# A change to a kernel

A Trainium2 kernel in raw Bass. Each change is traced through the code before it is run; then its result is given, and at the end why.

## The reference

~~~python
import numpy as np
import jax
import jax.numpy as jnp
def _softmax(x, axis=-1):
    return jax.nn.softmax(x, axis=axis)
def _gelu(x):
    return jax.nn.gelu(x, approximate=True)
def _silu(x):
    return jax.nn.silu(x)
def _sigmoid(x):
    return jax.nn.sigmoid(x)
def _layernorm(x, axis=-1, eps=1e-05):
    m = jnp.mean(x, axis=axis, keepdims=True)
    v = jnp.var(x, axis=axis, keepdims=True)
    return (x - m) / jnp.sqrt(v + eps)
def _scatter_add(tgt, idx, src, axis=0):
    return tgt.at[idx].add(src)
def _segment_sum(src, seg, n):
    return jax.ops.segment_sum(src, seg, n)
kernel_name = 'mk_macaron_d1_jaxref_r4_7a5e9a'
def setup_inputs(seed: int=0):
    np.random.seed(seed)
    _w = jnp.asarray
    def _L0_attn_setup():
        import jax, jax.numpy as jnp
        import numpy as np
        DIM = 256
        NUM_HEADS = 16
        DIM_HEAD = DIM // NUM_HEADS
        def _softmax(logits, axis=-1):
            logits = logits - jnp.max(logits, axis=axis, keepdims=True)
            e = jnp.exp(logits)
            return e / jnp.sum(e, axis=axis, keepdims=True)
        key = jax.random.key(seed)
        kx, kq, kk, kv, ko = jax.random.split(key, 5)
        s = 1.0 / np.sqrt(DIM)
        return {'x': jax.random.normal(kx, (4, 512, DIM), dtype=jnp.float32), 'Wq': jax.random.uniform(kq, (DIM, DIM), jnp.float32, -s, s), 'Wk': jax.random.uniform(kk, (DIM, DIM), jnp.float32, -s, s), 'Wv': jax.random.uniform(kv, (DIM, DIM), jnp.float32, -s, s), 'Wo': jax.random.uniform(ko, (DIM, DIM), jnp.float32, -s, s)}
    _L0_attn_in = _L0_attn_setup()
    def _L0_ffn_setup():
        import jax, jax.numpy as jnp
        import numpy as np
        BLOCK = 16
        _GRID = jnp.array([0.0, 0.5, 1.0, 1.5, 2.0, 3.0, 4.0, 6.0], dtype=jnp.float32)
        _MID = jnp.array([0.25, 0.75, 1.25, 1.75, 2.5, 3.5, 5.0], dtype=jnp.float32)
        def fp4_quant_dequant(x):
            shape = x.shape
            xb = x.reshape(shape[:-1] + (shape[-1] // BLOCK, BLOCK))
            scale = jnp.max(jnp.abs(xb), axis=-1, keepdims=True) / 6.0
            scale = jnp.maximum(scale, jnp.float32(1e-12))
            xn = xb / scale
            idx = jnp.searchsorted(_MID, jnp.abs(xn))
            q = _GRID[idx] * jnp.sign(xn) * scale
            return q.reshape(shape)
        def fp4_linear(x, w):
            xq = fp4_quant_dequant(x)
            wq = fp4_quant_dequant(w)
            return jnp.einsum('bsk,nk->bsn', xq, wq)
        key = jax.random.key(seed)
        k1, k2, k3, k4 = jax.random.split(key, 4)
        H, I = (256, 704)
        x = jax.random.normal(k1, (4, 1024, H), dtype=jnp.float32)
        w_gate = jax.random.normal(k2, (I, H), dtype=jnp.float32) * 0.02
        w_up = jax.random.normal(k3, (I, H), dtype=jnp.float32) * 0.02
        w_down = jax.random.normal(k4, (H, I), dtype=jnp.float32) * 0.02
        return {'x': x, 'w_gate': w_gate, 'w_up': w_up, 'w_down': w_down}
    _L0_ffn_in = _L0_ffn_setup()
    _d = {'L0_attn_x': _L0_attn_in['x'], 'L0_attn_Wq': _L0_attn_in['Wq'], 'L0_attn_Wk': _L0_attn_in['Wk'], 'L0_attn_Wv': _L0_attn_in['Wv'], 'L0_attn_Wo': _L0_attn_in['Wo'], 'L0_ffn_w_gate': _L0_ffn_in['w_gate'], 'L0_ffn_w_up': _L0_ffn_in['w_up'], 'L0_ffn_w_down': _L0_ffn_in['w_down']}
    _x0 = _d['L0_attn_x']
    _d['L0_attn_x'] = jax.random.normal(jax.random.fold_in(jax.random.key(seed), 1), (8, 1024, 256), dtype=_x0.dtype)
    del _x0
    return _d
def reference(L0_attn_x, L0_attn_Wq, L0_attn_Wk, L0_attn_Wv, L0_attn_Wo, L0_ffn_w_gate, L0_ffn_w_up, L0_ffn_w_down):
    def _L0_attn_ref(x, Wq, Wk, Wv, Wo):
        import jax, jax.numpy as jnp
        import numpy as np
        DIM = 256
        NUM_HEADS = 16
        DIM_HEAD = DIM // NUM_HEADS
        def _softmax(logits, axis=-1):
            logits = logits - jnp.max(logits, axis=axis, keepdims=True)
            e = jnp.exp(logits)
            return e / jnp.sum(e, axis=axis, keepdims=True)
        B, T, D = x.shape
        H, Dh = (NUM_HEADS, DIM_HEAD)
        q = (x @ Wq.T).reshape(B, T, H, Dh).transpose(0, 2, 1, 3)
        k = (x @ Wk.T).reshape(B, T, H, Dh).transpose(0, 2, 1, 3)
        v = (x @ Wv.T).reshape(B, T, H, Dh).transpose(0, 2, 1, 3)
        scale = Dh ** (-0.5)
        logits = jnp.einsum('bhqd,bhkd->bhqk', q, k) * scale
        causal_mask = jnp.triu(jnp.ones((T, T), dtype=bool), k=1)
        neg = -jnp.finfo(logits.dtype).max
        logits = jnp.where(causal_mask, neg, logits)
        attn = _softmax(logits, axis=-1)
        out = jnp.einsum('bhqk,bhkd->bhqd', attn, v)
        out = out.transpose(0, 2, 1, 3).reshape(B, T, D)
        return out @ Wo.T
    def _L0_ffn_ref(x, w_gate, w_up, w_down):
        import jax, jax.numpy as jnp
        import numpy as np
        BLOCK = 16
        _GRID = jnp.array([0.0, 0.5, 1.0, 1.5, 2.0, 3.0, 4.0, 6.0], dtype=jnp.float32)
        _MID = jnp.array([0.25, 0.75, 1.25, 1.75, 2.5, 3.5, 5.0], dtype=jnp.float32)
        def fp4_quant_dequant(x):
            shape = x.shape
            xb = x.reshape(shape[:-1] + (shape[-1] // BLOCK, BLOCK))
            scale = jnp.max(jnp.abs(xb), axis=-1, keepdims=True) / 6.0
            scale = jnp.maximum(scale, jnp.float32(1e-12))
            xn = xb / scale
            idx = jnp.searchsorted(_MID, jnp.abs(xn))
            q = _GRID[idx] * jnp.sign(xn) * scale
            return q.reshape(shape)
        def fp4_linear(x, w):
            xq = fp4_quant_dequant(x)
            wq = fp4_quant_dequant(w)
            return jnp.einsum('bsk,nk->bsn', xq, wq)
        gate = fp4_linear(x, w_gate)
        y = fp4_linear(x, w_up)
        h = jax.nn.silu(gate) * y
        return fp4_linear(h, w_down)
    x = L0_attn_x
    x = x + 0.5 * _L0_ffn_ref(_layernorm(x, axis=-1), L0_ffn_w_gate, L0_ffn_w_up, L0_ffn_w_down)
    x = x + _L0_attn_ref(_layernorm(x, axis=-1), L0_attn_Wq, L0_attn_Wk, L0_attn_Wv, L0_attn_Wo)
    x = x + 0.5 * _L0_ffn_ref(_layernorm(x, axis=-1), L0_ffn_w_gate, L0_ffn_w_up, L0_ffn_w_down)
    return x
_drawn_inputs = setup_inputs
def setup_inputs(seed=0):
    import zlib
    import numpy as np
    out = dict(_drawn_inputs(seed))
    spreads = {}
    factors = {'L0_attn_Wq': 5.036, 'L0_attn_Wk': 4.892}
    for name, (base, spread) in spreads.items():
        noise = np.random.default_rng([zlib.crc32(name.encode()), seed]).standard_normal(out[name].shape)
        drawn = base * np.exp(spread * noise) if base else spread * noise
        out[name] = jnp.asarray(drawn.astype(out[name].dtype))
    for name, factor in factors.items():
        out[name] = (out[name] * factor).astype(out[name].dtype)
    return out
~~~

## The kernel

This version passes the check below. Parts that the changes do not touch are left out, as marked.

~~~python
import numpy as np
import concourse.bass as bass
from concourse import mybir
from contextlib import ExitStack
F32 = mybir.dt.float32
BF16 = mybir.dt.bfloat16
F32R = mybir.dt.float32r
U32 = mybir.dt.uint32
ALU = mybir.AluOpType
ACT = mybir.ActivationFunctionType
AX = mybir.AxisListType
P = 128
BATCH, SEQ, DIM = 8, 1024, 256
HIDDEN = 704
HEADS, DH = 16, 16
ROWS = BATCH * SEQ
TILES = ROWS // P
SEQ_TILES = SEQ // P
# ... lines 19 to 24 left out
CHUNK = 512
# ... lines 26 to 30 left out
TIE_DOWN = 1.0 + 2.0 ** -22
SCALE_MIN = 1e-12
GROUP = 4
# ... lines 34 to 39 stand in the diff
def flat(ap):
    return ap.rearrange("p o c -> p (o c)")
def blocks(ap):
# ... lines 43 to 47 left out
def build(nc, x_in, wq_in, wk_in, wv_in, wo_in, wg_in, wu_in, wd_in, y_out):
    V, S, G, T = nc.vector, nc.scalar, nc.gpsimd, nc.tensor
    top = ExitStack()
    with top:
        def sem(name):
            return top.enter_context(nc.semaphore(name))
        def sb(ctx, name, shape, dt):
            return ctx.enter_context(nc.sbuf_tensor(name, shape, dt))
        bank = [top.enter_context(nc.psum_tensor(f"bank{i}", [P, CHUNK], F32)) for i in range(4)]
        wide = [top.enter_context(nc.psum_tensor(f"wide{i}", [P, 2, CHUNK], F32)) for i in range(2)]
        xs = sb(top, "xs", [P, TILES, DIM], F32)
        def split_weight(ctx, name, shape):
            return [sb(ctx, f"{name}_{part}", shape, F32R) for part in ("hi", "lo")]
        wguT = split_weight(top, "wguT", [P, KD, 2 * HIDDEN])
        wdT = split_weight(top, "wdT", [P, KH, DIM])
        woT = split_weight(top, "woT", [P, KD, DIM])
# ... lines 64 to 78 stand in the diff
        y_view = y_out.rearrange("b (t p) d -> p (b t) d", p=P)
        x_loaded = [sem(f"x_loaded{i}") for i in range(BATCH)]
        with ExitStack() as ctx:
# ... lines 82 to 84 left out
            WN = KH * DIM
# ... lines 86 to 89 left out
            mm = sb(ctx, "w_magic", [P, WN], F32)
            uu = sb(ctx, "w_u", [P, WN], F32)
            zeroed, consts, w_step, w_ready, w_tp, w_hi, w_lo = (
# ... lines 93 to 112 left out
            with nc.Block() as block:
                @block.sync
                def _(sp):
# ... lines 116 to 125 left out
                    for b in range(BATCH):
                        t = slice(b * SEQ_TILES, (b + 1) * SEQ_TILES)
                        sp.dma_start(xs[:, t, :], x_view[:, t, :]).then_inc(x_loaded[b], 16)
                @block.gpsimd
# ... lines 130 to 153 stand in the diff
                        n = WN if w < 2 else KD * HIDDEN
                        nb = n // BLK
                        wr = raw[w][:, :, :].rearrange("p a b -> p (a b)")
# ... lines 157 to 180 left out
                    for n, (_, src, dst, cols, rows) in enumerate(turns):
                        q, slot = divmod(n, 4)
                        dve.wait_ge(w_hi, min(4 * (q + 1), len(turns)))
                        V.tensor_tensor(dst[1], bank[q % W_BANKS][0:cols, slot * P:slot * P + rows],
# ... lines 185 to 191 stand in the diff
                        else:
                            pe.wait_ge(w_loaded[3], 64)
# ... lines 194 to 200 left out
                def _(act):
                    for n, (_, src, dst, cols, rows) in enumerate(turns):
                        q, slot = divmod(n, 4)
                        act.wait_ge(w_tp, min(4 * (q + 1), len(turns)))
                        S.copy(dst[0], bank[q % W_BANKS][0:cols, slot * P:slot * P + rows]).then_inc(w_hi, 1)
# ... lines 206 to 209 left out
        def feed_forward(phase, store):
            base = phase * TILES
            s = ffn_sem
            AHEAD = 4
            with ExitStack() as ctx:
# ... lines 215 to 252 left out
                with nc.Block() as block:
# ... lines 254 to 277 left out
                                V.bn_stats(stats[:], x_tile(i + 4)).then_inc(s["stats"], 1)
# ... lines 279 to 457 left out
                    if store:
                        @block.sync
                        def _(sp):
                            with sp.Fori(0, TILES // 2) as it:
                                sp.wait_ge(s["resid"], it * 2 + (base + 2))
                                sp.dma_start(y_view[:, bass.ds(it * 2, 2), :],
# ... lines 464 to 470 stand in the diff
            s = qkv_sem
            CT = CHUNK // P
            CHUNKS = ROWS // CHUNK
            with ExitStack() as ctx:
                stats = sb(ctx, "qkv_stats", [P, CT, 6], F32)
                aggr = sb(ctx, "qkv_aggr", [P, CT, 2], F32)
                eps_var = sb(ctx, "qkv_eps_var", [P, CT], F32)
                rstd = sb(ctx, "qkv_rstd", [P, CT], F32)
                z = sb(ctx, "qkv_z", [P, CT, DIM], F32)
# ... lines 480 to 486 stand in the diff
                def done(eng, name, c):
                    if isinstance(c, int) and c < 0:
                        return
                    eng.wait_ge(s[name], c + 1)
# ... lines 491 to 502 left out
                with nc.Block() as block:
                    @block.vector
                    def _(dve):
                        def step(c, par, turn):
# ... lines 507 to 526 left out
                            if ahead:
# ... lines 528 to 533 left out
                                done(dve, "zT_hi", c + 1)
                                for k in range(KD):
# ... lines 536 to 544 stand in the diff
                        def step(c, par, turn):
                            if has(c + 1):
                                done(pool, "aggr", c + 1)
                                G.tensor_tensor(eps_var[:], aggr[:, :, 1:2].rearrange("p t o -> p (t o)"),
                                                eps_tile[:, :], ALU.add).then_inc(s["eps"], 1)
                                done(pool, "eps", c + 1)
                                done(pool, "z", c)
                                G.tensor_tensor(rstd[:], eps_var[:], minus_half[:, 0:CT],
                                                ALU.pow).then_inc(s["rstd"], 1)
                        chunks(pool, step)
                    @block.tensor
                    def _(pe):
                        def step(c, par, turn):
# ... lines 558 to 580 left out
                            if has(c + 1):
                                done(pe, "z", c + 1)
                                done(pe, "zT_lo", c)
                                for t in range(CT):
                                    for k in range(KD):
                                        last = T.transpose(zT_ps[:, k, t * P:(t + 1) * P],
                                                           z[:, t, k * P:(k + 1) * P], ident[:])
                                last.then_inc(s["zT"], 1)
# ... lines 589 to 595 stand in the diff
                                    act.wait_ge(parts_out[par], turn * 64)
                                    act.wait_ge(v_out[par], turn * 16)
                                for j in range(4):
                                    act.wait_ge(s["qk"], c * 4 + (j + 1))
                                    S.copy(parts[:, par, j, 0, :], qk_ps[j][:, :]).then_inc(s["hi"], 1)
                                for j in range(4):
                                    act.wait_ge(s["rest"], c * 4 + (j + 1))
# ... lines 603 to 608 left out
                            if has(c + 1):
# ... lines 610 to 612 left out
                                last.then_inc(s["zT_hi"], 1)
                        chunks(act, step)
                    @block.sync
                    def _(sp):
                        def step(c, par, turn):
# ... lines 618 to 624 stand in the diff
                            for j in range(4):
                                m = (j % 2) * P
                                sp.dma_start(qk_parts[j // 2][:, m:m + P, bass.ds(c * CHUNK, CHUNK)]
                                             .rearrange("a p c -> p a c"), parts[:, par, j, :, :]
                                             ).then_inc(parts_out[par], 16)
                        chunks(sp, step)
                        for par in range(2):
# ... lines 632 to 638 stand in the diff
        ao_stored = [sem(f"ao_stored{r}") for r in range(2)]
        def attention():
            s = att_sem
# ... lines 642 to 655 stand in the diff
                mT = sb(ctx, "mT", [GROUP * SEQ_TILES, 2, P], BF16)
                o_sb = sb(ctx, "o_sb", [P, CHUNK], F32)
                rl = sb(ctx, "rl", [P, 4, GROUP], F32)
                ao = sb(ctx, "ao", [P, 2, 4, GROUP * DH], F32)
                scores = wide
                o_ps, misc_ps, smax_ps = bank[0], bank[1], bank[2:4]
                pairs = (("scoresA", "probsA"), ("scoresB", "probsB"))
                def once(eng, name, n, k):
                    value = n + k
                    if isinstance(value, int) and value <= 0:
                        return
                    eng.wait_ge(s[name], value)
                def groups(eng, group):
                    for g in range(GROUPS):
                        group(0, g, False)
                    with eng.Fori(1, BATCH - 1) as b:
                        for g in range(GROUPS):
# ... lines 673 to 682 stand in the diff
                        def fill(b, g):
                            r = g % RING
# ... lines 685 to 688 left out
                            for part, times in ((0, 3), (1, 2), (2, 1)):
                                for n in range(times):
                                    sp.dma_start(qs[at:at + DH, r, :, :], q[part]).then_inc(stack_loaded[r], 16)
# ... lines 692 to 699 stand in the diff
                            n = b * GROUPS + g
                            once(sp, "m_lo", n, 1)
                            once(sp, "m_hi", n, 1)
                            slot = max_rows[bass.ds(n, 1), :, :].rearrange("o a c -> (o a) c")
                            sp.dma_start(slot.rearrange("a (u q) -> u a q", q=P), mT[:, :, :]
                                         ).then_inc(s["m_stored"], 16)
                            sp.wait_ge(s["m_stored"], n * 16 + 16)
                            sp.dma_start(qs[STACK:STACK_MAX, r, :, :].rearrange("p h t -> p (h t)"), slot
                                         ).then_inc(max_loaded[r], 16)
                        def send_out(b, g, j):
                            n2 = (b * GROUPS + g) * 2 + j
                            once(sp, "ao", n2, 1)
# ... lines 712 to 738 stand in the diff
                        def max_units(b, g, lo, hi):
# ... lines 740 to 790 stand in the diff
                        def turn_out(b, g, j):
                            n = b * GROUPS + g
                            once(pe, "o_sb", n * 2, j + 1)
                            if isinstance(n, int):
                                once(pe, "m_lo", 0, min(n + 2, NG))
                            else:
                                once(pe, "m_lo", n, 2)
                            once(pe, "ao", n * 2, j)
# ... lines 799 to 836 stand in the diff
                            if not (isinstance(n, int) and n == 0):
                                act.wait_ge(s["m_stored"], n * 16)
                            S.copy(mT[:, 0, :], misc_ps[0:GROUP * SEQ_TILES, 0:P]).then_inc(s["m_hi"], 1)
                        def copy_out(b, g, j):
                            n = b * GROUPS + g
# ... lines 842 to 880 stand in the diff
                            once(dve, "mT", n, 0)
                            V.tensor_reduce(row_max[:], part_max[:, :, :, :].rearrange("p h t c -> p (h t) c"),
                                            AX.X, ALU.max).then_inc(s["mx"], 1)
                        def m_lo(b, g):
                            n = b * GROUPS + g
                            once(dve, "m_hi", n, 1)
                            V.tensor_tensor(mT[:, 1, :], misc_ps[0:GROUP * SEQ_TILES, 0:P], mT[:, 0, :],
                                            ALU.subtract).then_inc(s["m_lo"], 1)
                        def divide(b, g, j):
# ... lines 890 to 892 left out
                            V.reciprocal(rl[:, :, :], sums[:, :, :, DH:DH + 1].rearrange("p t h o -> p t (h o)")
                                         ).then_inc(s["rl"], 1)
                            once(dve, "rl", n * 2, j + 1)
                            if not (isinstance(n, int) and n == 0):
                                dve.wait_ge(ao_stored[j], n * 16)
                            V.tensor_tensor(ao[:, j, :, :].rearrange("p t (h d) -> p t h d", h=GROUP),
# ... lines 899 to 921 stand in the diff
            s = out_sem
            CT = CHUNK // P
            CHUNKS = ROWS // CHUNK
            with ExitStack() as ctx:
                a = sb(ctx, "out_a", [P, 2, CT, DIM], F32)
                aT = [sb(ctx, f"out_aT_{part}", [P, 2, KD, CHUNK], F32R) for part in ("hi", "lo")]
# ... lines 928 to 938 left out
                with nc.Block() as block:
                    @block.sync
                    def _(sp):
                        def step(c, par):
                            done(sp, "aT", c - 2)
                            sp.dma_start(a[:, par, :, :], attn_rows[bass.ds(c * CHUNK, CHUNK), :]
                                         .rearrange("(t p) c -> p t c", p=P)).then_inc(a_loaded[par], 16)
                        chunks(sp, step)
# ... lines 947 to 971 left out
                    def _(act):
                        def step(c, par):
                            done(act, "aT", c)
                            done(act, "proj", c - 2)
                            for k in range(KD):
                                last = S.copy(aT[0][:, par, k, :], aT_ps[:, k, :])
                            last.then_inc(s["aT_hi"], 1)
                        chunks(act, step)
                    @block.vector
                    def _(dve):
                        def step(c, par):
                            done(dve, "aT_hi", c)
                            for k in range(KD):
                                last = V.tensor_tensor(aT[1][:, par, k, :], aT_ps[:, k, :],
# ... lines 986 to 988 left out
                            for u in range(2):
                                rows = xs[:, bass.ds(c * CT + 2 * u, 2), :].rearrange("p t c -> p (t c)")
                                last = V.tensor_tensor(rows, proj_ps[:, u, :], rows, ALU.add)
# ... lines 992 to 1017 left out
~~~

## The check

Each version is built for the chip and then run in the instruction-level simulator with its race detector on. The run must end, and the outputs must be finite and agree with the reference within bounds. A version can fail by a data race, a semaphore race, a deadlock, NaN or inf, wrong values, a read of memory that it has not written, or a refusal by the build. The simulator fills memory that was never written with NaN and refuses most reads of bytes that still belong to an earlier tile.

## Change 1, to the kernel above

~~~diff
--- before.py
+++ after.py
@@ -34,6 +34,7 @@
 GROUPS = HEADS // GROUP
 STACK = 6 * DH
 STACK_MAX = STACK + 2
+VCOLS = DH + 1
 VPAD = 32
 RING = 4
 MASKED = -1.0e30
@@ -64,15 +65,14 @@
         ident = sb(top, "ident", [P, P], F32)
         neg_ident = sb(top, "neg_ident", [P, P], F32R)
         ident_bf = sb(top, "ident_bf", [P, P], BF16)
-        mask_qk = sb(top, "mask_qk", [P, P], BF16)
-        mask_kq = sb(top, "mask_kq", [P, P], BF16)
+        mask_qk = sb(top, "mask_qk", [P, GROUP, P], BF16)
         relu_bias = sb(top, "relu_bias", [P, 1], F32)
         minus_half = sb(top, "minus_half", [P, 4], F32)
         eps_tile = sb(top, "eps_tile", [P, 4], F32)
         until_qkv = top.enter_context(ExitStack())
         wqkvT = split_weight(until_qkv, "wqkvT", [P, 3, KD, DIM])
         qk_parts = [nc.dram_tensor(f"{n}_parts", [3, DIM, ROWS], BF16, kind="Internal").ap() for n in "qk"]
-        v_pad = nc.dram_tensor("v_pad", [TILES, P, HEADS, VPAD], F32, kind="Internal").ap()
+        v_ones = nc.dram_tensor("v_ones", [TILES, P, HEADS, VCOLS], F32, kind="Internal").ap()
         max_rows = nc.dram_tensor("max_rows", [BATCH * GROUPS, 2, GROUP * SEQ], BF16, kind="Internal").ap()
         attn_rows = nc.dram_tensor("attn_rows", [ROWS, DIM], F32, kind="Internal").ap()
         x_view = x_in.rearrange("b (t p) d -> p (b t) d", p=P)
@@ -130,24 +130,21 @@
                 def _(pool):
                     G.memset(ident[:], 0.0).then_inc(consts, 1)
                     G.memset(mask_qk[:], 0.0).then_inc(consts, 1)
-                    G.memset(mask_kq[:], 0.0).then_inc(consts, 1)
                     G.memset(relu_bias[:], -MAGIC_FLOOR).then_inc(consts, 1)
                     G.memset(minus_half[:], -0.5).then_inc(consts, 1)
                     G.memset(eps_tile[:], EPS).then_inc(consts, 1)
-                    pool.wait_ge(consts, 6)
+                    pool.wait_ge(consts, 5)
                     G.affine_select(out=ident[:], in_=ident[:], compare_op=ALU.not_equal, fill=1.0, base=0,
                                     pattern=[[-1, P]], channel_multiplier=1).then_inc(consts, 1)
                     G.affine_select(out=mask_qk[:], in_=mask_qk[:], compare_op=ALU.is_ge, fill=MASKED, base=0,
-                                    pattern=[[-1, P]], channel_multiplier=1).then_inc(consts, 1)
-                    G.affine_select(out=mask_kq[:], in_=mask_kq[:], compare_op=ALU.is_ge, fill=MASKED, base=0,
-                                    pattern=[[1, P]], channel_multiplier=-1).then_inc(consts, 1)
-                    pool.wait_ge(consts, 7)
+                                    pattern=[[0, GROUP], [-1, P]], channel_multiplier=1).then_inc(consts, 1)
+                    pool.wait_ge(consts, 6)
                     G.tensor_copy(ident_bf[:], ident[:]).then_inc(consts, 1)
                 @block.vector
                 def _(dve):
                     V.memset(raw[0][:, KH - 1, :], 0.0)
                     V.memset(raw[1][:, KH - 1, :], 0.0).then_inc(zeroed, 1)
-                    dve.wait_ge(consts, 7)
+                    dve.wait_ge(consts, 6)
                     V.tensor_scalar(neg_ident[:], ident[:], -1.0, None, ALU.mult)
                     step = 0
                     for w in range(3):
@@ -185,7 +182,7 @@
                                         dst[0].bitcast(F32), ALU.subtract).then_inc(w_lo, 1)
                 @block.tensor
                 def _(pe):
-                    pe.wait_ge(consts, 10)
+                    pe.wait_ge(consts, 8)
                     for n, (w, src, _, _, _) in enumerate(turns):
                         if w < 3:
                             pe.wait_ge(w_ready, w + 1)
@@ -464,7 +461,7 @@
                                              xs[:, bass.ds(it * 2, 2), :]).then_inc(s["stored"], 16)
                             sp.wait_ge(s["stored"], 16 * (TILES // 2))
         qkv_sem = {n: sem(f"qkv_{n}") for n in
-                   "stats aggr eps rstd z zT zT_hi zT_lo qk hi rest mid lo v v_sb pad".split()}
+                   "stats aggr eps rstd z zT zT_hi zT_lo qk hi rest mid lo v v_sb ones".split()}
         parts_out = [sem(f"qkv_parts_out{i}") for i in range(2)]
         v_out = [sem(f"qkv_v_out{i}") for i in range(2)]
         def project_qkv():
@@ -480,7 +477,7 @@
                 zT = [sb(ctx, f"qkv_zT_{part}", [P, 2, KD, CHUNK], F32R) for part in ("hi", "lo")]
                 parts = sb(ctx, "qkv_parts", [P, 2, 4, 3, CHUNK], BF16)
                 rest = sb(ctx, "qkv_rest", [P, 4, CHUNK], F32)
-                vst = sb(ctx, "qkv_vst", [P, 2, CT, HEADS, VPAD], F32)
+                vst = sb(ctx, "qkv_vst", [P, 2, CT, HEADS, VCOLS], F32)
                 zT_ps = wide[0]
                 qk_ps = bank
                 v_ps = wide[1]
@@ -536,9 +533,7 @@
                                     last = V.tensor_tensor(zT[1][:, 1 - par, k, :], zT_ps[:, k, :],
                                                            zT[0][:, 1 - par, k, :].bitcast(F32), ALU.subtract)
                                 last.then_inc(s["zT_lo"], 1)
-                        V.memset(vst[:, :, :, :, DH:VPAD], 0.0).then_inc(s["pad"], 1)
-                        dve.wait_ge(s["pad"], 1)
-                        V.memset(vst[:, :, :, :, DH:DH + 1], 1.0).then_inc(s["pad"], 1)
+                        V.memset(vst[:, :, :, :, DH:VCOLS], 1.0).then_inc(s["ones"], 1)
                         chunks(dve, step)
                     @block.gpsimd
                     def _(pool):
@@ -589,7 +584,7 @@
                         chunks(pe, step)
                     @block.scalar
                     def _(act):
-                        act.wait_ge(s["pad"], 2)
+                        act.wait_ge(s["ones"], 1)
                         def step(c, par, turn):
                             if has(c):
                                 if not (isinstance(c, int) and c < 2):
@@ -618,7 +613,7 @@
                             if not has(c):
                                 return
                             sp.wait_ge(s["v_sb"], c * 2 + 2)
-                            sp.dma_start(v_pad[bass.ds(c * CT, CT), :, :, :].rearrange("t p h d -> p t (h d)"),
+                            sp.dma_start(v_ones[bass.ds(c * CT, CT), :, :, :].rearrange("t p h d -> p t (h d)"),
                                          vst[:, par, :, :, :].rearrange("p t h d -> p t (h d)")
                                          ).then_inc(v_out[par], 16)
                             sp.wait_ge(s["lo"], c * 4 + 4)
@@ -632,7 +627,7 @@
                             sp.wait_ge(v_out[par], 16 * (CHUNKS // 2))
                             sp.wait_ge(parts_out[par], 64 * (CHUNKS // 2))
         att_sem = {n: sem(f"att_{n}") for n in
-                   ("ones smax reduced mx mT m_hi m_lo m_stored scoresA scoresB probsA probsB pv o_sb oT "
+                   ("cleared smax reduced mx mT m_hi m_lo m_stored scoresA scoresB probsA probsB causal pv o_sb oT "
                     "rl ao filled").split()}
         stack_loaded = [sem(f"stack_loaded{r}") for r in range(RING)]
         max_loaded = [sem(f"max_loaded{r}") for r in range(RING)]
@@ -642,14 +637,22 @@
             NG = BATCH * GROUPS
             STEPS = [(0, t) for t in range(4)] + [(1, t) for t in range(8)]
             NS = len(STEPS)
-            UNITS = [(h, t, c) for h in range(GROUP) for t in range(SEQ_TILES) for c in range(1 + t // 4)]
+            widths = [CHUNK - max(0, t - 4 * j) * P for j, t in STEPS]
+            DIAG = [i for i, (j, t) in enumerate(STEPS) if t >= 4 * j]
+            UNITS = []
+            for t in range(SEQ_TILES):
+                for c in range(1 + t // 4):
+                    w = min(CHUNK, (t + 1) * P - c * CHUNK)
+                    per = CHUNK // w
+                    UNITS += [(h, per, t, c, w) for h in range(0, GROUP, per)]
             NU = len(UNITS)
-            PER_STEP = NU // NS
-            LOADS = 6 + 1
+            BEFORE = [round(NU * sum(widths[:i]) / sum(widths)) for i in range(NS + 1)]
+            SLOTS = {1: (0, 1, 0, 0, 0), 2: (1, 0, 0, 1, 0), 3: (1, 0, 1, 0, 1), 4: (1, 1, 0, 1, 1), 5: (1, 1, 1, 1, 1)}
+            LOADS = 6 + 6 + 1
             with ExitStack() as ctx:
                 qs = sb(ctx, "q_stack", [P, RING, GROUP, SEQ], BF16)
                 ks = sb(ctx, "k_stack", [P, RING, GROUP, SEQ], BF16)
-                vs = sb(ctx, "v_group", [P, RING, SEQ_TILES, GROUP, VPAD], F32)
+                vs = sb(ctx, "v_group", [P, RING, SEQ_TILES, GROUP, VCOLS], F32)
                 probs = sb(ctx, "probs", [P, 2, 2, 2, CHUNK], F32)
                 part_max = sb(ctx, "part_max", [P, GROUP, SEQ_TILES, 2], F32)
                 row_max = sb(ctx, "row_max", [P, GROUP * SEQ_TILES], F32)
@@ -673,10 +676,15 @@
                             group(b, g, False)
                     for g in range(GROUPS):
                         group(BATCH - 1, g, True)
+                LAST = (BATCH - 1, GROUPS - 1)
                 def later(b, g, ahead, last):
                     if last and g + ahead >= GROUPS:
                         return None
                     return b + (g + ahead) // GROUPS, (g + ahead) % GROUPS
+                def before(b, g):
+                    if g:
+                        return b, g - 1
+                    return None if isinstance(b, int) and b == 0 else (b - 1, GROUPS - 1)
                 with nc.Block() as block:
                     @block.sync
                     def _(sp):
@@ -692,8 +700,8 @@
                                     sp.dma_start(ks[at:at + DH, r, :, :], k[n]).then_inc(stack_loaded[r], 16)
                                     at += DH
                             sp.dma_start(vs[:, r, :, :, :].rearrange("p t h d -> p t (h d)"),
-                                         v_pad[bass.ds(b * SEQ_TILES, SEQ_TILES), :,
-                                               g * GROUP:(g + 1) * GROUP, :].rearrange("t p h d -> p t (h d)")
+                                         v_ones[bass.ds(b * SEQ_TILES, SEQ_TILES), :,
+                                                g * GROUP:(g + 1) * GROUP, :].rearrange("t p h d -> p t (h d)")
                                          ).then_inc(stack_loaded[r], 16)
                         def send_max(b, g):
                             r = g % RING
@@ -712,27 +720,27 @@
                             rows = attn_rows[bass.ds(b * SEQ + j * CHUNK, CHUNK), g * GROUP * DH:(g + 1) * GROUP * DH]
                             sp.dma_start(rows.rearrange("(t p) c -> p t c", p=P), ao[:, j, :, :]
                                          ).then_inc(ao_stored[j], 16)
-                        sp.wait_ge(s["ones"], 1)
                         for g in range(3):
                             fill(0, g)
-                        for g in range(2):
-                            send_max(0, g)
+                        send_max(0, 0)
                         def group(b, g, last):
                             n = b * GROUPS + g
-                            nxt = later(b, g, 3, last)
+                            prev, nxt = before(b, g), later(b, g, 3, last)
                             if nxt:
                                 once(sp, "pv", n * NS, 0)
                                 fill(*nxt)
-                            send_out(b, g, 0)
-                            nxt = later(b, g, 2, last)
+                            if prev:
+                                send_out(*prev, 1)
+                            nxt = later(b, g, 1, last)
                             if nxt:
                                 send_max(*nxt)
-                            send_out(b, g, 1)
+                            send_out(b, g, 0)
                         groups(sp, group)
+                        send_out(*LAST, 1)
                         for j in range(2):
                             sp.wait_ge(ao_stored[j], 16 * NG)
                     def loaded(eng, b, g):
-                        eng.wait_ge(stack_loaded[g % RING], b * (16 * 13) + 16 * 13)
+                        eng.wait_ge(stack_loaded[g % RING], b * (16 * LOADS) + 16 * LOADS)
                     @block.tensor
                     def _(pe):
                         pe.wait_ge(s["filled"], 1)
@@ -740,51 +748,49 @@
                             r = g % RING
                             n = b * GROUPS + g
                             for u in range(lo, hi):
-                                h, t, c = UNITS[u]
-                                ps = smax_ps[u % 2]
+                                h0, per, t, c, w = UNITS[u]
+                                ps = smax_ps[u % 2][:, 0:per * w].rearrange("p (h w) -> p h w", h=per)
                                 once(pe, "reduced", n * NU, u - 1)
-                                w = min(CHUNK, (t + 1) * P - c * CHUNK)
-                                diag = c == t // 4
-                                mm = T.matmul(ps[:, 0:w], qs[0:STACK, r, h, t * P:(t + 1) * P],
-                                              ks[0:STACK, r, h, c * CHUNK:c * CHUNK + w], start=True, stop=True)
-                                if diag:
-                                    mm = T.matmul(ps[:, w - P:w], ident_bf[:], mask_qk[:], start=False, stop=True,
-                                                  skip_group_check=True)
+                                for e in range(per):
+                                    mm = T.matmul(ps[:, e, :], qs[0:STACK, r, h0 + e, t * P:(t + 1) * P],
+                                                  ks[0:STACK, r, h0 + e, c * CHUNK:c * CHUNK + w],
+                                                  start=e == 0, stop=True, skip_group_check=True)
+                                if c == t // 4:
+                                    mm = T.matmul(ps[:, :, w - P:w], ident_bf[:], mask_qk[:, 0:per, :], start=False,
+                                                  stop=True, skip_group_check=True)
                                 mm.then_inc(s["smax"], 1)
                         def turn_max(b, g):
                             n = b * GROUPS + g
                             once(pe, "mx", n, 1)
-                            once(pe, "m_lo", n, 0)
+                            if not (isinstance(n, int) and n <= 1):
+                                once(pe, "ao", n * 2, -2)
                             T.transpose(misc_ps[0:GROUP * SEQ_TILES, 0:P], row_max[:], ident[:]).then_inc(s["mT"], 1)
-                        def score_pair(b, g, i, pair):
+                        def score_head(b, g, i, pair, e):
                             r = g % RING
                             n = b * GROUPS + g
                             j, t = STEPS[i]
-                            first = max(0, t - 4 * j) * P
-                            w = CHUNK - first
-                            diag = t >= 4 * j
-                            once(pe, pairs[pair][1], n * NS, i)
-                            for e in range(2):
-                                h = 2 * pair + e
-                                mm = T.matmul(scores[pair][:, e, 0:w], ks[0:STACK_MAX, r, h, t * P:(t + 1) * P],
-                                              qs[0:STACK_MAX, r, h, j * CHUNK + first:(j + 1) * CHUNK],
-                                              start=True, stop=True)
-                                if diag:
-                                    mm = T.matmul(scores[pair][:, e, 0:P], ident_bf[:], mask_kq[:], start=False,
-                                                  stop=True, skip_group_check=True)
-                            mm.then_inc(s[pairs[pair][0]], 1)
+                            h = 2 * pair + e
+                            if e == 0:
+                                once(pe, pairs[pair][1], n * NS, i)
+                            mm = T.matmul(scores[pair][:, e, 0:widths[i]], ks[0:STACK_MAX, r, h, t * P:(t + 1) * P],
+                                          qs[0:STACK_MAX, r, h, (j + 1) * CHUNK - widths[i]:(j + 1) * CHUNK],
+                                          start=True, stop=True)
+                            if e == 1:
+                                mm.then_inc(s[pairs[pair][0]], 1)
                         def values(b, g, i):
                             r = g % RING
                             n = b * GROUPS + g
                             j, t = STEPS[i]
-                            first = max(0, t - 4 * j) * P
-                            w = CHUNK - first
-                            for name in ("probsA", "probsB"):
-                                once(pe, name, n * NS, i + 1)
+                            w = widths[i]
+                            if i in DIAG:
+                                once(pe, "causal", n * (2 * len(DIAG)), 2 * DIAG.index(i) + 2)
+                            else:
+                                for name in ("probsA", "probsB"):
+                                    once(pe, name, n * NS, i + 1)
                             if t == 0:
                                 once(pe, "o_sb", n * 2, j)
                             for h in range(GROUP):
-                                mm = T.matmul(o_ps[h * VPAD:(h + 1) * VPAD, first:CHUNK], vs[:, r, t, h, :],
+                                mm = T.matmul(o_ps[h * VPAD:h * VPAD + VCOLS, CHUNK - w:CHUNK], vs[:, r, t, h, :],
                                               probs[:, h // 2, i % 2, h % 2, 0:w],
                                               start=t == 0, stop=t == 4 * j + 3)
                             mm.then_inc(s["pv"], 1)
@@ -799,38 +805,41 @@
                             for t in range(4):
                                 mm = T.transpose(misc_ps[:, t * P:(t + 1) * P], o_sb[:, t * P:(t + 1) * P], ident[:])
                             mm.then_inc(s["oT"], 1)
-                        for g in range(2):
-                            loaded(pe, 0, g)
-                            max_units(0, g, 0, NU)
-                            turn_max(0, g)
+                        loaded(pe, 0, 0)
+                        max_units(0, 0, 0, NU)
+                        turn_max(0, 0)
+                        loaded(pe, 0, 1)
+                        max_units(0, 1, 0, NU)
                         def group(b, g, last):
-                            nxt = later(b, g, 2, last)
+                            prev, nxt, ahead = before(b, g), later(b, g, 1, last), later(b, g, 2, last)
                             pe.wait_ge(max_loaded[g % RING], b * 16 + 16)
-                            if nxt:
-                                loaded(pe, *nxt)
+                            if ahead:
+                                loaded(pe, *ahead)
                             for i in range(NS):
-                                lo = i * PER_STEP
-                                score_pair(b, g, i, 0)
-                                if nxt:
-                                    max_units(*nxt, lo, lo + 1)
-                                score_pair(b, g, i, 1)
-                                if nxt:
-                                    max_units(*nxt, lo + 1, lo + 2)
-                                if i:
-                                    values(b, g, i - 1)
-                                if nxt:
-                                    max_units(*nxt, lo + 2, lo + PER_STEP)
+                                slots = SLOTS[BEFORE[i + 1] - BEFORE[i]]
+                                u = BEFORE[i]
+                                for part in range(5):
+                                    if part < 4:
+                                        score_head(b, g, i, part // 2, part % 2)
+                                    elif i:
+                                        values(b, g, i - 1)
+                                    elif prev:
+                                        values(*prev, NS - 1)
+                                    if ahead:
+                                        max_units(*ahead, u, u + slots[part])
+                                        u += slots[part]
+                                if i == 1 and prev:
+                                    turn_out(*prev, 1)
+                                if i == 3 and nxt:
+                                    turn_max(*nxt)
                                 if i == 6:
                                     turn_out(b, g, 0)
-                            values(b, g, NS - 1)
-                            turn_out(b, g, 1)
-                            if nxt:
-                                n = b * GROUPS + g
-                                once(pe, "ao", n * 2, 2)
-                                turn_max(*nxt)
                         groups(pe, group)
+                        values(*LAST, NS - 1)
+                        turn_out(*LAST, 1)
                     @block.scalar
                     def _(act):
+                        act.wait_ge(s["cleared"], 2)
                         def m_hi(b, g):
                             n = b * GROUPS + g
                             once(act, "mT", n, 1)
@@ -842,39 +851,55 @@
                             once(act, "pv", n * NS, (4, 12)[j])
                             once(act, "oT", n * 2, j)
                             S.copy(o_sb[:], o_ps[:, :]).then_inc(s["o_sb"], 1)
-                        for g in range(2):
-                            m_hi(0, g)
+                        m_hi(0, 0)
                         def group(b, g, last):
                             n = b * GROUPS + g
-                            for i, (j, t) in enumerate(STEPS):
-                                w = CHUNK - max(0, t - 4 * j) * P
+                            prev, nxt = before(b, g), later(b, g, 1, last)
+                            for i, w in enumerate(widths):
                                 for pair, (sc, pr) in enumerate(pairs):
                                     once(act, sc, n * NS, i + 1)
-                                    once(act, "pv", n * NS, max(i - 1, 0))
+                                    once(act, "pv", n * NS, i - 1)
                                     S.activation(probs[:, pair, i % 2, :, 0:w], scores[pair][:, :, 0:w], ACT.Exp,
                                                  scale=DH ** -0.5).then_inc(s[pr], 1)
+                                if i == 0 and prev:
+                                    copy_out(*prev, 1)
                                 if i == 4:
                                     copy_out(b, g, 0)
-                            copy_out(b, g, 1)
-                            nxt = later(b, g, 2, last)
-                            if nxt:
-                                m_hi(*nxt)
+                                    if nxt:
+                                        m_hi(*nxt)
                         groups(act, group)
+                        copy_out(*LAST, 1)
+                    @block.gpsimd
+                    def _(pool):
+                        def group(b, g, last):
+                            n = b * GROUPS + g
+                            for i in DIAG:
+                                for pair, (_, pr) in enumerate(pairs):
+                                    once(pool, pr, n * NS, i + 1)
+                                    pool.nop(nofuse=True)
+                                    block_of = probs[:, pair, i % 2, :, 0:P]
+                                    G.affine_select(out=block_of, in_=block_of, compare_op=ALU.is_ge, fill=0.0, base=0,
+                                                    pattern=[[0, 2], [1, P]], channel_multiplier=-1
+                                                    ).then_inc(s["causal"], 1)
+                        groups(pool, group)
                     @block.vector
                     def _(dve):
                         for r in range(RING):
                             mm = V.memset(ks[STACK:STACK_MAX, r, :, :], -1.0)
-                        mm.then_inc(s["filled"], 1)
-                        V.memset(part_max[:], MASKED).then_inc(s["ones"], 1)
-                        dve.wait_ge(s["ones"], 1)
+                        V.memset(part_max[:], MASKED).then_inc(s["cleared"], 1)
+                        V.memset(o_ps[:, :], 0.0).then_inc(s["cleared"], 1)
+                        dve.wait_ge(s["cleared"], 2)
+                        V.memset(rl[:], 0.0).then_inc(s["filled"], 1)
                         def reduce_units(b, g, lo, hi):
                             n = b * GROUPS + g
                             for u in range(lo, hi):
-                                h, t, c = UNITS[u]
-                                w = min(CHUNK, (t + 1) * P - c * CHUNK)
+                                h0, per, t, c, w = UNITS[u]
+                                if u == 0:
+                                    once(dve, "mx", n, 0)
                                 once(dve, "smax", n * NU, u + 1)
-                                V.tensor_reduce(part_max[:, h, t, c:c + 1], smax_ps[u % 2][:, 0:w], AX.X,
-                                                ALU.max).then_inc(s["reduced"], 1)
+                                V.tensor_reduce(part_max[:, h0:h0 + per, t, c],
+                                                smax_ps[u % 2][:, 0:per * w].rearrange("p (h w) -> p h w", h=per),
+                                                AX.X, ALU.max).then_inc(s["reduced"], 1)
                         def finish_max(b, g):
                             n = b * GROUPS + g
                             once(dve, "reduced", n * NU, NU)
@@ -899,23 +924,27 @@
                                             sums[:, :, :, 0:DH],
                                             rl[:, :, :].unsqueeze(3).broadcast_to([P, 4, GROUP, DH]),
                                             ALU.mult).then_inc(s["ao"], 1)
-                        for g in range(2):
-                            reduce_units(0, g, 0, NU)
-                            finish_max(0, g)
-                            m_lo(0, g)
+                        reduce_units(0, 0, 0, NU)
+                        finish_max(0, 0)
+                        reduce_units(0, 1, 0, 4)
+                        m_lo(0, 0)
+                        reduce_units(0, 1, 4, NU)
+                        finish_max(0, 1)
                         def group(b, g, last):
-                            nxt = later(b, g, 2, last)
+                            prev, nxt, ahead = before(b, g), later(b, g, 1, last), later(b, g, 2, last)
                             for i in range(NS):
-                                if nxt:
-                                    reduce_units(*nxt, i * PER_STEP, (i + 1) * PER_STEP)
-                                if i == 6:
+                                if ahead:
+                                    reduce_units(*ahead, BEFORE[i], BEFORE[i + 1])
+                                if i == 2 and prev:
+                                    divide(*prev, 1)
+                                if i == 5 and nxt:
+                                    m_lo(*nxt)
+                                if i == 7:
                                     divide(b, g, 0)
-                            if nxt:
-                                finish_max(*nxt)
-                            divide(b, g, 1)
-                            if nxt:
-                                m_lo(*nxt)
+                            if ahead:
+                                finish_max(*ahead)
                         groups(dve, group)
+                        divide(*LAST, 1)
         out_sem = {n: sem(f"out_{n}") for n in "aT aT_hi aT_lo proj resid".split()}
         a_loaded = [sem(f"a_loaded{i}") for i in range(2)]
         def project_out():
~~~

### Trace

1. The diff, in order.
 - Constants: `VCOLS = 17`; `mask_qk` becomes [P, 4, P], `mask_kq` goes; DRAM `v_pad` becomes `v_ones`, 17 columns per head.
 - Set-up: one memset and one select fewer; `consts` waits become 5, 6, 6 and 8.
 - Projection: `vst` narrows, semaphore `pad` becomes `ones`.
 - Attention tables: `widths`, `DIAG`, packed `UNITS`, `BEFORE`, `SLOTS`, `LOADS`; semaphores `cleared`, `causal`.
 - Sync: the `ones` wait goes, `send_max` runs one group ahead, `send_out(…, 1)` moves into the next group.
 - PE: packed max matmuls, single-head scores, values into 17 rows of `o_ps`, moved turns.
 - ACT: moved copies. Pool: new causal select on `probs`. DVE: memsets of `o_ps` and `rl`, packed reductions, moved divides.

2. `consts`: five memsets reach 5, the ident select 6, the mask select 7, the copy 8. DVE needs ident and waits for 6; PE waits for 8. The `ident_bf` copy waits for 6. Counts agree.

3. `vst`: one memset writes column 16 to 1.0, `ones` reaches 1, and ACT waits for 1. Columns 0 to 15 come from the v copy (left out). The store and `fill` both use `VCOLS`, so the 68 floats per (t, p) of a group match. `LOADS` = 13 equals 6 q, 6 k and 1 v loads, matching the old literal 13.

4. Tables. `widths` = 512, 384, 256, 128, 512 five times, 384, 256, 128; sum 4608. Units per t: 1, 2, 4, 4, 5, 6, 8, 8, so NU = 38. `BEFORE` = 0, 4, 7, 10 (9.5 rounds to even), 11, 15, 19, 23, 27, 32, 35, 37, 38. Differences are 4, 3, 3, 1, 4, 4, 4, 4, 5, 3, 2, 1; every one is a key of `SLOTS`, and every tuple sums to its key. NU is even, so `u % 2` alternates across groups; the wait `n * NU + u - 1` is exactly "two units back reduced".

5. Can packed heads spoil each other in one bank? For t = 1, two heads take columns 0:256 and 256:512. Only `e == 0` has `start`; the Trainium skill's PSUM page says that it clears the bank's bits and a later matmul without it overwrites where the bit is clear. Head 1 therefore overwrites, and the mask matmul adds on set bits of columns `w - P:w` per head. At most 512 columns. The reduction reads [P, per, w] into `part_max[:, h0:h0+per, t, c]`, shape [P, per]. At u = 0 the `mx` wait keeps the previous `finish_max` ahead. Sound.

6. Values write 17 rows at 32h, but `copy_out` reads all 128 partitions. Who writes rows 17 to 31? `V.memset(o_ps[:, :], 0.0)`. ACT waits `cleared` 2, and PE waits `filled`, raised by the `rl` memset behind `cleared` 2. The PSUM page says that `first_mm` clears bits only, and that inactive partitions of a written quadrant keep data. The zeros stay, and the transpose sees finite rows. The ks memsets lost their own increment, but they precede that same DVE chain, strict FIFO per the skill, so `filled` covers them.

7. The removed sync wait on `ones`: `fill` writes qs, ks and vs, while the memsets touch ks rows 96:98, `part_max`, `o_ps` and `rl`. q and k loads fill six blocks of 16 rows, up to 96; the start of `at` is left out, but six blocks below `STACK` fit only from 0. No overlap.

8. Causal select. Scores put keys on partitions and queries in columns beginning at the diagonal block. Value `q - k >= 0` keeps q ≥ k: `[1, P]` with multiplier -1 is right, shape [P, 2, P]. Pool works in SBUF. `DIAG` holds 8 steps, so 16 increments per group; PE waits `n*16 + 2*idx + 2`, both pairs. Pool waited on probs first, so ACT's other columns are ordered too. ACT rewrites a probs slot only at pv `n*12 + i - 1`: at i = 0, step 10 of the previous group; at i = 2, step 0. Both are the slot's last use, and `values` follows Pool.

9. Could unmasked future scores overflow exp before the select? The subtracted max covers causal keys only. Scaled logits have standard deviation near 8 (q about 2.9, k about 2.8, 16 dims, times 0.25). A large early-row gap is perhaps 50 to 60, below 88. An inf would anyway lie in elements that the select fills. Unlikely.

10. `misc_ps` now takes, per group n: `turn_out(n-1, 1)` at i = 1, `turn_max(n+1)` at i = 3, `turn_out(n, 0)` at i = 6.
 - The first waits `m_lo` n+1 and `ao` 2n-1: group n's max was read, and so was divide(n-1, 0).
 - `turn_max(n+1)` waits `ao` 2n: divide(n-1, 1) done.
 - The third waits `m_lo` n+2.
 - For n = 0, `turn_max(1)` has no wait on `m_lo(0)`. `max_loaded[0]` was awaited first, and `send_max(0, 0)` waited for `m_lo` and `m_hi`. Ordered.

11. Cycles, middle group n. PE i = 0 issues scores, then values(n-1, 11); ACT does exp 0, then `copy_out(n-1, 1)` on pv 12n; PE i = 1 turns it, DVE divides at i = 2 after 10 units. Units 7 to 9 are issued by PE after that turn, so DVE is fed. PE i = 3 gets `ao` 2n; ACT's `m_hi` at i = 4 gets `mT`; DVE's `m_lo` at i = 5 follows; PE i = 6 gets `m_lo` n+2 and `o_sb` 2n+1; DVE divides at i = 7. values(n, 4) at PE i = 5 waits `o_sb` 2n+1, which ACT gives after pv 12n+4, issued at PE i = 4. No loop.

12. Sync: `fill(n+3)` overwrites slot (n-1) % 4 on pv 12n, the last reader. `send_max(n+1)` waits `m_lo` and `m_hi` n+2, then PE's next group gets `max_loaded`. `send_out(n-1, 1)` precedes divide(n, 1)'s wait on `ao_stored[1]`.

13. Ends. n = 0: `before` gives None and waits at or below 0 are skipped. First loop trip b = 1, g = 0 gives prev (0, 3). n = 31: `m_lo` is capped at 32, and the trailing calls finish value 11, turn, copy, divide and store. Complete.

14. The riskiest new access is the full read of `o_ps` with 17 rows written per quadrant, closed by `V.memset(o_ps[:, :], 0.0)` and `act.wait_ge(s["cleared"], 2)`. Residual doubt rests on the exp range of future keys and the left-out divide lines. A pass is expected.

Verdict before the run: it passes the check (chance of passing: 83 in 100).

### Result

The version produced NaN or inf.

~~~text
NonfiniteError: dt.float32@wide0_set:[[1024, 128], [1, 1024]]_acted has 2 nonfinite elements, 0.00152587890625%
~~~

## Trying a fix

The exp input read from `wide0`, head pair 0, is shown after activation: 128 partitions of 1024 elements, two heads by `w` = 512. Two of 131072 are nonfinite, which is 0.0015258789 %. Deleting the `mask_kq` matmul from the scores set it off. The subtracted maximum still comes from `mask_qk`, so covers only causal keys, and nothing bounds a future key in a diagonal block; step 9 dismissed this. Once a scaled gap passes about 88.7, fp32 exp gives inf, and the check sees it before Pool's select. A repair can leave headroom in the exponent. A bias of -60 moves the limit to about 148 and multiplies numerators and the ones-column sum by the same factor, so the division cancels it. Both pairs share the activation line; restoring the mask matmul would undo the change.

~~~diff
--- before.py
+++ after.py
@@ -657,4 +657,5 @@
                 part_max = sb(ctx, "part_max", [P, GROUP, SEQ_TILES, 2], F32)
                 row_max = sb(ctx, "row_max", [P, GROUP * SEQ_TILES], F32)
+                exp_bias = sb(ctx, "exp_bias", [P, 1], F32)
                 mT = sb(ctx, "mT", [GROUP * SEQ_TILES, 2, P], BF16)
                 o_sb = sb(ctx, "o_sb", [P, CHUNK], F32)
@@ -861,5 +862,5 @@
                                     once(act, "pv", n * NS, i - 1)
                                     S.activation(probs[:, pair, i % 2, :, 0:w], scores[pair][:, :, 0:w], ACT.Exp,
-                                                 scale=DH ** -0.5).then_inc(s[pr], 1)
+                                                 bias=exp_bias[:], scale=DH ** -0.5).then_inc(s[pr], 1)
                                 if i == 0 and prev:
                                     copy_out(*prev, 1)
@@ -887,4 +888,5 @@
                         for r in range(RING):
                             mm = V.memset(ks[STACK:STACK_MAX, r, :, :], -1.0)
+                        V.memset(exp_bias[:], -60.0)
                         V.memset(part_max[:], MASKED).then_inc(s["cleared"], 1)
                         V.memset(o_ps[:, :], 0.0).then_inc(s["cleared"], 1)
~~~

Gaps up to about 148 now stay finite. The largest causal term is near 9e-27, still leaving about 27 in exponent before subnormals, and its reciprocal is finite. ACT waits for `cleared` 2, behind the bias memset in DVE's queue; no count changes, and the tile adds four bytes per partition. Risks are a still larger gap, rounding near -60 of about 2e-6 that the later quantisation may amplify, and another fault not yet reached. Chance of passing: 82 in 100.

The patched version passed the check.

The run confirms that headroom before the exponential removes the nonfinite elements. On a chip the patched version was not run. It removes the reported nonfinite elements for these inputs. In both versions the select fills those elements with 0.0 before PE reads them, so by the code the patch likely only quiets the check: the final result would be the same up to rounding. The -60 is headroom, not a bound: a scaled gap above about 148 would still overflow. It gives up argument precision and exponent range at the small end. "restoring the mask matmul would undo the change" goes too far: packed units, moved turns and 17-column values would remain. Another place to mend is `score_head`, before the exponential.

## Why change 1 failed

The rule under this check is that an exponential must stay finite on every element it computes, also on those discarded later. The fp32 limit is arithmetic. Before the change, `mask_kq` added `MASKED`, -1.0e30, to the future keys in PSUM, so their exponential was 0.

On a chip (not run), the offending elements are the ones that `fill=0.0` replaces, and PE waits on `causal` before reading. By the code, likely only the checker objects.

The trace in hindsight. Step 9 asked the right question and closed it wrongly: "A large early-row gap is perhaps 50 to 60, below 88". The standard deviation near 8 recounts correctly, but it is an average over all queries. The score is a product of two random vectors, and a query with a large norm widens its whole row. For query 0 the maximum is its own score alone, which may be well below zero, while 127 future keys of the tile compete across 128 batch and head pairs. The tail was guessed, and no printed line bounds it.

The step's second defence, "An inf would anyway lie in elements that the select fills", concerns the final output only. Step 8 checked the select's direction and ordering, which hold, but not that its input is finite. The slot arithmetic of step 4 recounts correctly.

To carry over. When a causal mask moves from before the exponential to after it, check whether the subtracted maximum still covers every element that is exponentiated. If it covers only the kept ones, the discarded ones can overflow, and a later fill does not keep this simulator from stopping at the exponential.
